# A change to a kernel

A Trainium2 kernel in Tile. Each change is traced through the code before it is run; then its result is given, and at the end why.

## The reference

~~~python
import numpy as np
import jax
import jax.numpy as jnp
def _softmax(x, axis=-1):
    return jax.nn.softmax(x, axis=axis)
def _gelu(x):
    return jax.nn.gelu(x, approximate=True)
def _silu(x):
    return jax.nn.silu(x)
def _sigmoid(x):
    return jax.nn.sigmoid(x)
def _layernorm(x, axis=-1, eps=1e-05):
    m = jnp.mean(x, axis=axis, keepdims=True)
    v = jnp.var(x, axis=axis, keepdims=True)
    return (x - m) / jnp.sqrt(v + eps)
def _scatter_add(tgt, idx, src, axis=0):
    return tgt.at[idx].add(src)
def _segment_sum(src, seg, n):
    return jax.ops.segment_sum(src, seg, n)
kernel_name = 'mk_sandwich_d1_jaxref_r4_da796e'
def setup_inputs(seed: int=0):
    np.random.seed(seed)
    _w = jnp.asarray
    def _L0_attn_setup():
        import jax, jax.numpy as jnp
        import numpy as np
        N_HEAD = 16
        N_EMBED = 512
        N_BLOCK = 512
        THETA = 10000.0
        def _rope_cos_sin(n_head, head_dim):
            freqs = THETA ** (-(jnp.arange(0, head_dim, 2, dtype=jnp.float32) / head_dim))
            t = jnp.arange(n_head, dtype=jnp.float32)
            ang = jnp.outer(t, freqs)
            return (jnp.cos(ang)[None, :, None, :], jnp.sin(ang)[None, :, None, :])
        def _apply_rope(x, cos, sin):
            B, H, T, hd = x.shape
            xp = x.reshape(B, H, T, hd // 2, 2)
            a, b = (xp[..., 0], xp[..., 1])
            out = jnp.stack([a * cos - b * sin, a * sin + b * cos], axis=-1)
            return out.reshape(B, H, T, hd)
        key = jax.random.key(seed)
        ks = jax.random.split(key, 5)
        E = N_EMBED
        x = jax.random.normal(ks[0], (2, 512, E), dtype=jnp.float32)
        s = 1.0 / np.sqrt(E)
        w_attn = jax.random.normal(ks[1], (E, 3 * E), dtype=jnp.float32) * s
        b_attn = jnp.zeros((3 * E,), dtype=jnp.float32)
        w_proj = jax.random.normal(ks[2], (E, E), dtype=jnp.float32) * s
        b_proj = jnp.zeros((E,), dtype=jnp.float32)
        return {'x': x, 'w_attn': w_attn, 'b_attn': b_attn, 'w_proj': w_proj, 'b_proj': b_proj}
    _L0_attn_in = _L0_attn_setup()
    def _L0_ffn_setup():
        import jax, jax.numpy as jnp
        import numpy as np
        EPS = 1e-06
        Q_B = 128.0
        def layer_norm(x):
            mean = jnp.mean(x, axis=-1, keepdims=True)
            var = jnp.var(x, axis=-1, keepdims=True)
            return (x - mean) / jnp.sqrt(var + EPS)
        def absmax_quant(x):
            gamma = jnp.max(jnp.abs(x), axis=-1, keepdims=True)
            x_hat = jnp.clip(x * Q_B / gamma, -Q_B + EPS, Q_B - EPS)
            return x_hat * gamma / Q_B
        def ternarize_weights(w):
            gamma = jnp.mean(jnp.abs(w))
            return jnp.sign(jnp.round(w / (gamma + EPS))) * gamma
        def bitlinear(x, w):
            xn = layer_norm(x)
            x_hat = xn + jax.lax.stop_gradient(absmax_quant(xn) - xn)
            w_hat = w + jax.lax.stop_gradient(ternarize_weights(w) - w)
            return jnp.einsum('bsd,od->bso', x_hat, w_hat)
        key = jax.random.key(seed)
        k1, k2, k3 = jax.random.split(key, 3)
        B, S, D = (4, 512, 512)
        x = jax.random.normal(k1, (B, S, D), dtype=jnp.float32)
        w_fc = jax.random.normal(k2, (4 * D, D), dtype=jnp.float32) / np.sqrt(D)
        w_proj = jax.random.normal(k3, (D, 4 * D), dtype=jnp.float32) / np.sqrt(4 * D)
        return {'x': x, 'w_fc': w_fc, 'w_proj': w_proj}
    _L0_ffn_in = _L0_ffn_setup()
    _d = {'L0_attn_x': _L0_attn_in['x'], 'L0_attn_w_attn': _L0_attn_in['w_attn'], 'L0_attn_b_attn': _L0_attn_in['b_attn'], 'L0_attn_w_proj': _L0_attn_in['w_proj'], 'L0_attn_b_proj': _L0_attn_in['b_proj'], 'L0_ffn_w_fc': _L0_ffn_in['w_fc'], 'L0_ffn_w_proj': _L0_ffn_in['w_proj']}
    _x0 = _d['L0_attn_x']
    _d['L0_attn_x'] = jax.random.normal(jax.random.fold_in(jax.random.key(seed), 1), (8, 512, 512), dtype=_x0.dtype)
    del _x0
    return _d
def reference(L0_attn_x, L0_attn_w_attn, L0_attn_b_attn, L0_attn_w_proj, L0_attn_b_proj, L0_ffn_w_fc, L0_ffn_w_proj):
    def _L0_attn_ref(x, w_attn, b_attn, w_proj, b_proj):
        import jax, jax.numpy as jnp
        import numpy as np
        N_HEAD = 16
        N_EMBED = 512
        N_BLOCK = 512
        THETA = 10000.0
        def _rope_cos_sin(n_head, head_dim):
            freqs = THETA ** (-(jnp.arange(0, head_dim, 2, dtype=jnp.float32) / head_dim))
            t = jnp.arange(n_head, dtype=jnp.float32)
            ang = jnp.outer(t, freqs)
            return (jnp.cos(ang)[None, :, None, :], jnp.sin(ang)[None, :, None, :])
        def _apply_rope(x, cos, sin):
            B, H, T, hd = x.shape
            xp = x.reshape(B, H, T, hd // 2, 2)
            a, b = (xp[..., 0], xp[..., 1])
            out = jnp.stack([a * cos - b * sin, a * sin + b * cos], axis=-1)
            return out.reshape(B, H, T, hd)
        B, T, E = x.shape
        H = N_HEAD
        hd = E // H
        qkv = x @ w_attn + b_attn
        q, k, v = jnp.split(qkv, 3, axis=-1)
        q = q.reshape(B, T, H, hd).transpose(0, 2, 1, 3)
        k = k.reshape(B, T, H, hd).transpose(0, 2, 1, 3)
        v = v.reshape(B, T, H, hd).transpose(0, 2, 1, 3)
        cos, sin = _rope_cos_sin(H, hd)
        q = _apply_rope(q, cos, sin)
        k = _apply_rope(k, cos, sin)
        scores = jnp.einsum('bhtd,bhsd->bhts', q, k)
        causal = jnp.tril(jnp.ones((T, T), dtype=bool))
        scores = jnp.where(causal[None, None], scores, jnp.float32(-jnp.inf))
        attn = jax.nn.softmax(scores, axis=-1) * E ** (-0.5)
        o = jnp.einsum('bhts,bhsd->bhtd', attn, v)
        o = o.transpose(0, 2, 1, 3).reshape(B, T, E)
        return o @ w_proj + b_proj
    def _L0_ffn_ref(x, w_fc, w_proj):
        import jax, jax.numpy as jnp
        import numpy as np
        EPS = 1e-06
        Q_B = 128.0
        def layer_norm(x):
            mean = jnp.mean(x, axis=-1, keepdims=True)
            var = jnp.var(x, axis=-1, keepdims=True)
            return (x - mean) / jnp.sqrt(var + EPS)
        def absmax_quant(x):
            gamma = jnp.max(jnp.abs(x), axis=-1, keepdims=True)
            x_hat = jnp.clip(x * Q_B / gamma, -Q_B + EPS, Q_B - EPS)
            return x_hat * gamma / Q_B
        def ternarize_weights(w):
            gamma = jnp.mean(jnp.abs(w))
            return jnp.sign(jnp.round(w / (gamma + EPS))) * gamma
        def bitlinear(x, w):
            xn = layer_norm(x)
            x_hat = xn + jax.lax.stop_gradient(absmax_quant(xn) - xn)
            w_hat = w + jax.lax.stop_gradient(ternarize_weights(w) - w)
            return jnp.einsum('bsd,od->bso', x_hat, w_hat)
        h = bitlinear(x, w_fc)
        h = jax.nn.gelu(h, approximate=False)
        return bitlinear(h, w_proj)
    x = L0_attn_x
    x = x + _layernorm(_L0_attn_ref(_layernorm(x, axis=-1), L0_attn_w_attn, L0_attn_b_attn, L0_attn_w_proj, L0_attn_b_proj), axis=-1)
    x = x + _layernorm(_L0_ffn_ref(_layernorm(x, axis=-1), L0_ffn_w_fc, L0_ffn_w_proj), axis=-1)
    return x
_drawn_inputs = setup_inputs
def setup_inputs(seed=0):
    import zlib
    import numpy as np
    out = dict(_drawn_inputs(seed))
    spreads = {'L0_attn_b_attn': (0.0, 0.1), 'L0_attn_b_proj': (0.0, 0.1)}
    factors = {}
    for name, (base, spread) in spreads.items():
        noise = np.random.default_rng([zlib.crc32(name.encode()), seed]).standard_normal(out[name].shape)
        drawn = base * np.exp(spread * noise) if base else spread * noise
        out[name] = jnp.asarray(drawn.astype(out[name].dtype))
    for name, factor in factors.items():
        out[name] = (out[name] * factor).astype(out[name].dtype)
    return out
~~~

## The kernel

This version passes the check below. Parts that the changes do not touch are left out, as marked.

~~~python
from contextlib import ExitStack
import concourse.bass as bass
import concourse.tile as tile
from concourse import mybir
from concourse.bass import ts
from concourse.masks import make_causal_mask, make_identity
from concourse._compat import with_exitstack
F32 = mybir.dt.float32
F32R = mybir.dt.float32r
F16 = mybir.dt.float16
BF16 = mybir.dt.bfloat16
I32 = mybir.dt.int32
AF = mybir.ActivationFunctionType
ALU = mybir.AluOpType
AX = mybir.AxisListType
PSUM = bass.MemoryType.PSUM
DRAM = bass.MemoryType.DRAM
P = 128
N_HEAD = 16
HD = 32
THETA = 10000.0
EPS_LN = 1e-5
EPS_BIT = 1e-6
Q_B = 128.0
Q_S = 32768.0
MASKED = -float(2.0**100)
EXP_SHIFT = 5.5
KR = 3 * HD
KM = KR + 8
@with_exitstack
def block_kernel(
    ctx: ExitStack,
    tc: tile.TileContext,
# ... lines 34 to 37 left out
    b_proj: bass.AP,
    w_fcT: bass.AP,
    w_outT: bass.AP,
    rope: bass.AP,
    out: bass.AP,
):
    nc = tc.nc
    B, T, E = x.shape
    FF = w_fcT.shape[1]
    NT = T // P
    NE = E // P
    NF = FF // P
    NG = N_HEAD // 4
    NPAIR = N_HEAD // 2
# ... lines 52 to 68 stand in the diff
        return ps_mm.tile([P, 512], F32, tag="mm", name="mm")
    def sc_tile():
        return ps_sc.tile([P, 2, 512], F32, tag="sc", name="sc")
    def tiny(n=1, name="tiny"):
        return small.tile([P, n], F32, tag=f"{name}{n}", name=name)
    def f(ap):
# ... lines 75 to 80 stand in the diff
    make_causal_mask(nc, mask_b, mask_val=MASKED)
    ones = const.tile([P, P], F32)
    nc.gpsimd.memset(ones, 1.0)
    mhalf = const.tile([P, 1], F32)
    nc.gpsimd.memset(mhalf, -0.5)
    shift = const.tile([P, 1], F32)
    nc.gpsimd.memset(shift, EXP_SHIFT)
    def inv_sqrt(dst, var, eps):
        nc.gpsimd.tensor_scalar(dst, var, eps, None, ALU.add)
        nc.gpsimd.tensor_tensor(dst, dst, mhalf, ALU.pow)
    def stats(*rows):
        st = small.tile([P, 4, 6], F32, tag="st", name="st")
        mv = tiny(2, "mv")
        for j, r in enumerate(rows):
            nc.vector.bn_stats(st[:, j, :], r)
        nc.vector.bn_aggr(mv, st[:, : len(rows), :])
        return mv
    def split(dst_hi, dst_lo, src):
        nc.scalar.copy(dst_hi, src)
        nc.vector.tensor_tensor(dst_lo, src, f(dst_hi), ALU.subtract)
    def transpose4(rows):
        tr = mm_tile()
        for k in range(NE):
            nc.tensor.transpose(tr[:, ts(k, P)], rows[:, ts(k, P)], ident)
        return tr
    brow = hp_.tile([1, 2 * E], F32, tag="h", name="brow")
    nc.sync.dma_start(out=brow, in_=b_attn[None, : 2 * E])
    cs = x1p.tile([P, 2, E // 2], F32, tag="x1", name="cs")
# ... lines 109 to 112 left out
    def rotate(dst, w, c, s, eng):
        np_, n = w.shape[0], w.shape[1]
# ... lines 115 to 117 left out
        m = w.shape[2] // 2
        c = c[:np_, None, :].to_broadcast([np_, n, m])
        s = s[:np_, None, :].to_broadcast([np_, n, m])
        t1, t2 = (
            rowp.tile([P, n, m], F32, tag="row", name=f"rope{k}") for k in range(2)
        )
        eng.tensor_tensor(t1[:np_], a, c, ALU.mult)
        eng.tensor_tensor(t2[:np_], bb, s, ALU.mult)
        eng.tensor_tensor(dv[:, :, :, 0], t1[:np_], t2[:np_], ALU.subtract)
        t3, t4 = (
            rowp.tile([P, n, m], F32, tag="row", name=f"rope{k}") for k in range(2)
        )
        eng.tensor_tensor(t3[:np_], a, s, ALU.mult)
        eng.tensor_tensor(t4[:np_], bb, c, ALU.mult)
        eng.tensor_tensor(dv[:, :, :, 1], t3[:np_], t4[:np_], ALU.add)
    brot = srcp.tile([1, 2, E], F32, tag="src", name="brot")
# ... lines 134 to 136 left out
    bqk_ps = mm_tile()
    for s in range(2):
        for g in range(NG):
            n = s * NG + g
            nc.tensor.matmul(
                bqk_ps[:, n : n + 1], brot[0:1, s, ts(g, P)], ones[0:1, 0:1], start=True, stop=True
            )
    bqk = const.tile([P, 2 * NG], F32)
    nc.vector.tensor_copy(bqk, bqk_ps[:, : 2 * NG])
# ... lines 146 to 148 left out
    def keep(key, wt):
        w_dram[key] = dram.tile([P, 1024], F32, tag=f"wd{key}", name="wd")
        nc.sync.dma_start(out=w_dram[key], in_=f(wt))
# ... lines 152 to 156 left out
    def qk_weights(b, s, g):
        key = f"{'qk'[s]}{g}"
        if b:
            wt = weights(key)
        else:
            w = x1p.tile([P, NE, P], F32, tag="x1", name="wraw")
            nc.sync.dma_start(out=w, in_=wr[:, :, s * E + g * P : s * E + (g + 1) * P])
            rot = x1p.tile([P, NE, P], F32, tag="x1", name="rot")
            at = slice(g * P // 2, (g + 1) * P // 2)
# ... lines 166 to 172 left out
    vs = x1p.tile([P, E], F32, tag="x1", name="vs")
    bvs = const.tile([P, E], F32)
    vinv = const.tile([P, NE], F32)
    def v_scales():
# ... lines 177 to 199 left out
        nc.vector.tensor_scalar(inv, ex, 2.0**-14, None, ALU.mult)
        vi = mm_tile()
        for k in range(NE):
            nc.tensor.matmul(
                vi[:, k : k + 1], inv[0:1, ts(k, P)], ones[0:1, 0:1], start=True, stop=True
            )
        nc.vector.tensor_copy(vinv, vi[:, :NE])
    def v_weights(b, half):
        keys = [f"v{half}{h}" for h in range(2)]
        if b:
            wts = [weights(key) for key in keys]
        else:
            if half == 0:
                v_scales()
            w = hp_.tile([P, NE, 256], F32, tag="h", name="wraw")
            at = slice(half * 256, (half + 1) * 256)
            nc.sync.dma_start(out=w, in_=wr[:, :, 2 * E + half * 256 : 2 * E + (half + 1) * 256])
            nc.vector.tensor_tensor(
                w, w, vs[:, None, at].to_broadcast([P, NE, 256]), ALU.mult
            )
            w = w.rearrange("p c f -> p (c f)")
            wts = [w_tile() for _ in range(2)]
            nc.scalar.copy(wts[0], w)
            nc.vector.tensor_tensor(wts[1], w, f(wts[0]), ALU.subtract)
            for key, wt in zip(keys, wts):
                keep(key, wt)
        return [wt.rearrange("p (k f) -> p k f", k=NE) for wt in wts]
    bp_bc = const.tile([P, E], F32)
    nc.sync.dma_start(out=bp_bc, in_=b_proj.partition_broadcast(P))
    wph = const.tile([P, NE, E], F32R)
    wpl = const.tile([P, NE, E], F32R)
    def proj_weights():
        raw = hp_.tile([P, NE, E], F32, tag="h", name="wpraw")
        nc.sync.dma_start(out=raw, in_=w_proj.rearrange("(c p) f -> p c f", p=P))
        for k in range(NE):
            nc.vector.tensor_scalar(raw[:, k, :], raw[:, k, :], vinv[:, k : k + 1], None, ALU.mult)
        nc.scalar.copy(wph, raw)
        nc.vector.tensor_tensor(wpl, raw, f(wph), ALU.subtract)
    wfc = const.tile([P, NE, FF], BF16)
    wout = const.tile([P, NF, E], BF16)
    gqs = {}
    def ternarize(src, dst, n):
        dst = dst.rearrange("p c f -> p (c f)")
        total = dst.shape[1]
        piece = 2048
        nump = total // piece
        per = piece // src.shape[2] if src.shape[2] < piece else 1
        def load(i):
            t = hp_.tile([P, piece], F32, tag="h", name="tw")
            nc.sync.dma_start(
                out=t.rearrange("p (c f) -> p c f", c=per), in_=src[:, i * per : (i + 1) * per, :]
            )
            return t
        sums = const.tile([P, nump], F32, tag=f"tsum{n}", name="tsum")
        for i in range(nump):
            t = load(i)
            nc.scalar.activation(t, t, AF.Abs, accum_out=sums[:, i : i + 1])
            yield
        psum = const.tile([P, 1], F32, tag=f"tps{n}", name="tps")
        nc.vector.tensor_reduce(psum, sums, AX.X, ALU.add)
        tot = mm_tile()
        nc.tensor.matmul(tot[:, 0:1], ones, psum, start=True, stop=True)
        inv_n = 1.0 / (P * total)
        half = const.tile([P, 1], F32, tag=f"thalf{n}", name="thalf")
        nhalf = const.tile([P, 1], F32, tag=f"tnhalf{n}", name="tnhalf")
        gq = const.tile([P, 1], F32, tag=f"tgq{n}", name="tgq")
        nc.vector.tensor_scalar(half, tot[:, 0:1], inv_n, EPS_BIT, ALU.mult, ALU.add)
        nc.vector.tensor_scalar(half, half, 0.5, None, ALU.mult)
        nc.vector.tensor_scalar(nhalf, half, -1.0, None, ALU.mult)
        nc.vector.tensor_scalar(gq, tot[:, 0:1], inv_n, 1.0 / Q_S, ALU.mult, ALU.mult)
        gqs[n] = gq
# ... lines 271 to 277 stand in the diff
                    dst[:, ts(2 * i + j, piece // 2)], tj, half, neg, ALU.is_gt, ALU.subtract
                )
            yield
    NST = 3
    stacks = [const.tile([KM, 2, 2, T], F32R, tag=f"st{n}", name="st") for n in range(NST)]
# ... lines 283 to 289 stand in the diff
        const.tile([P, N_HEAD // 2, 2 * HD + 1], F16, tag=f"vt{n}", name="vt") for n in range(2 * NT)
    ]
    for t in vts:
# ... lines 293 to 309 stand in the diff
            xT = xTs[b]
            w = v_weights(b, half)
            for c in range(NT):
                vt = vts[half * NT + c]
                ps = mm_tile()
                n = 0
                for hw, hx in PASSES:
                    for k in range(NE):
                        nc.tensor.matmul(
                            ps[:, :256],
                            xT[hx][:, k, ts(c, P)],
                            w[hw][:, k, :],
                            start=(n == 0),
# ... lines 323 to 329 stand in the diff
                    bvs[:, ts(half, 256)].rearrange("p (h d) -> p h d", d=HD),
                    ALU.add,
                )
                hi = vt[:, :, 0:HD]
                nc.vector.tensor_copy(hi, v)
                nc.gpsimd.tensor_tensor(vt[:, :, HD : 2 * HD], v, hi, ALU.subtract)
                yield
# ... lines 337 to 342 stand in the diff
            n = 0
            for hw, hx in PASSES:
                for k in range(NE):
                    nc.tensor.matmul(
# ... lines 347 to 358 stand in the diff
            rows = slice((u % 2 * 2 + j) * HD, (u % 2 * 2 + j + 1) * HD)
            for n, sl in enumerate((slice(1, 3), slice(1, 4, 2), slice(0, 3, 2))):
                nc.sync.dma_start(out=f(st[ts(n, HD), j, :, :]), in_=f(src[rows, sl, :]))
        yield
    def maxima(u):
        st, nmx = stacks[u % NST], nmxs[u % 2]
        nm = small.tile([P, NT, 2], F32, tag="nmax", name="nmax")
        for i in range(NT):
            n = (i + 1) * P
            sc = sc_tile()
            for j in range(2):
                nc.tensor.matmul(
                    sc[:, j, : max(n, 256)],
                    st[0:KR, j, 0, ts(i, P)],
                    st[0:KR, j, 1, : max(n, 256)],
                    start=True,
                    stop=False,
                )
# ... lines 377 to 393 stand in the diff
        halves = probs[u] = []
        def exps(ps, shape):
            p = pp.tile([P, *shape], F32, tag="p", name="p")
# ... lines 397 to 404 stand in the diff
                dst, st[:, j, 1, ts(c, P)], st[:, j, 0, q0 * P :], start=True, stop=False
            )
        for j in range(2):
            ps = sc_tile()
            for c in range(2):
                key_block(ps[:, c, : T - c * P], j, c, c)
                nc.tensor.matmul(ps[:, c, :P], mask_b, ident_b, start=False, stop=True)
            flat = ps.rearrange("p c q -> p (c q)")
            halves.append(exps(flat[:, : 7 * P], [7 * P]))
            yield
        ps = sc_tile()
        for j in range(2):
            key_block(ps[:, j, : 2 * P], j, 3, 2)
            nc.tensor.matmul(ps[:, j, P : 2 * P], mask_b, ident_b, start=False, stop=True)
            key_block(ps[:, j, 2 * P :], j, 2, 2)
            nc.tensor.matmul(ps[:, j, 2 * P : 3 * P], mask_b, ident_b, start=False, stop=True)
        halves.append(exps(ps[:, :, P:], [2, 3 * P]))
        yield
    def weighted(u):
        b, p = divmod(u, NPAIR)
        halves = probs.pop(u)
        if p % 2 == 0:
            ons[b, p // 2] = act1.tile([P, NT, P], F32, tag="on", name="on")
        on = ons[b, p // 2]
# ... lines 429 to 435 stand in the diff
                    for half in range(2):
                        if c < 2:
                            t = halves[j][half]
                            at = i * P if c == 0 else (3 + i) * P
                        else:
                            t = halves[2][half][:, j, :]
                            at = 0 if c == 3 else (i - 1) * P
                        blocks.append((t[:, at : at + P], vt[c][:, h, :]))
                for n, (pt, v) in enumerate(blocks):
                    nc.tensor.matmul(
                        o[:, i, :], pt, v, start=(n == 0), stop=(n == len(blocks) - 1)
                    )
            rs = tiny(NT, "rs")
            nc.vector.reciprocal(rs, o[:, :, 2 * HD])
            os_ = small.tile([P, NT, HD], F32, tag="os", name="os", bufs=2)
            nc.vector.tensor_reduce(
                os_,
                o[:, :, : 2 * HD].rearrange("p i (a d) -> p i d a", a=2),
                AX.X,
                ALU.add,
            )
            nc.vector.scalar_tensor_tensor(
                on[:, :, ts(h % 4, HD)],
                os_,
                float(E) ** -0.5,
                rs[:, :, None].to_broadcast([P, NT, HD]),
                ALU.mult,
                ALU.mult,
            )
            yield
    def gather(b, g):
        on = ons.pop((b, g))
        tr = mm_tile()
        for i in range(NT):
            nc.tensor.transpose(tr[:, ts(i, P)], on[:, i, :], ident)
        oT = oTs[b, g] = [act1.tile([P, T], F32R, tag=f"oT{g}{h}", name="oT") for h in range(2)]
        split(oT[0], oT[1], tr)
        yield
    def norm_coeffs(mv, scale=None):
        nm, r = tiny(name="nm"), tiny(name="r")
        nc.gpsimd.tensor_scalar(nm, mv[:, 0:1], -1.0, None, ALU.mult)
        if scale is None:
            inv_sqrt(r, mv[:, 1:2], EPS_LN)
        else:
            nc.gpsimd.tensor_scalar(r, mv[:, 1:2], scale, scale, ALU.mult, ALU.mult)
            inv_sqrt(r, r, EPS_LN)
            nc.gpsimd.tensor_scalar(r, r, scale, None, ALU.mult)
        return nm, r
    def project(b, i):
        ps = mm_tile()
        n = 0
        for w, half in ((wph, 0), (wpl, 0), (wph, 1)):
            for k in range(NE):
                nc.tensor.matmul(
                    ps,
                    oTs[b, k][half][:, ts(i, P)],
                    w[:, k, :],
                    start=(n == 0),
# ... lines 494 to 499 stand in the diff
        nc.gpsimd.tensor_scalar(y, y, nm, r, ALU.add, ALU.mult)
        x1 = x1p.tile([P, E], F32, tag="x1", name="x1")
        nc.sync.dma_start(out=x1, in_=x[b, ts(i, P), :])
# ... lines 503 to 524 stand in the diff
        nc.vector.tensor_reduce(top, xs, AX.X, ALU.max, apply_absolute_value=True)
        r1, v2, sc = tiny(name="r1"), tiny(name="v2"), tiny(name="fsc")
        inv_sqrt(r1, mv[:, 1:2], EPS_LN)
        nc.gpsimd.tensor_scalar(v2, mv[:, 1:2], r1, r1, ALU.mult, ALU.mult)
# ... lines 529 to 547 stand in the diff
            nc.scalar.activation(
                h[:, ts(o2, 1024)],
                ps.rearrange("p a f -> p (a f)"),
                AF.Gelu,
                scale=sc,
                accum_out=hsum[:, o2 : o2 + 1],
            )
# ... lines 555 to 659 stand in the diff
    L0_attn_b_attn,
    L0_attn_w_proj,
    L0_attn_b_proj,
    L0_ffn_w_fc,
    L0_ffn_w_proj,
):
    import concourse.bacc as bacc
    import numpy as np
    from concourse.bass_utils import run_bass_kernel_spmd
    freqs = np.float32(THETA) ** -(np.arange(0, HD, 2, dtype=np.float32) / np.float32(HD))
    angles = np.outer(np.arange(N_HEAD, dtype=np.float32), freqs).reshape(-1)
    rope = np.stack([np.cos(angles), np.sin(angles)]).astype(np.float32)
    given = {
        "x": np.asarray(L0_attn_x),
        "w_attn": np.asarray(L0_attn_w_attn),
        "b_attn": np.asarray(L0_attn_b_attn),
        "w_proj": np.asarray(L0_attn_w_proj),
        "b_proj": np.asarray(L0_attn_b_proj),
        "w_fcT": np.asarray(L0_ffn_w_fc).T,
        "w_outT": np.asarray(L0_ffn_w_proj).T,
        "rope": rope,
    }
    nc = bacc.Bacc("TRN2", target_bir_lowering=False, num_devices=1)
    arrays, args = {}, []
    for name, a in given.items():
        a = np.ascontiguousarray(a)
        arrays[f"in_{name}"] = a
        args.append(
            nc.dram_tensor(
                f"in_{name}", a.shape, mybir.dt.from_np(a.dtype), kind="ExternalInput"
# ... lines 690 to 696 stand in the diff
~~~

## The check

Each version is built for the chip and then run in the instruction-level simulator with its race detector on. The run must end, and the outputs must be finite and agree with the reference within bounds. A version can fail by a data race, a semaphore race, a deadlock, NaN or inf, wrong values, a read of memory that it has not written, or a refusal by the build. The simulator fills memory that was never written with NaN and refuses most reads of bytes that still belong to an earlier tile. Tile gives a tile its slot at its first write; tiles of one tag take their slots in the order in which the code first writes them, while other ready work may be reordered; a deadlock over slots is found when the kernel is built. The race detector takes semaphore waits and drains, with what follows from them, as order. Queue order serves between TensorE's matmuls and transposes, except in the row-tile case below; on another engine it does not order a compute instruction's write after an earlier compute instruction's read, whatever the distance. It also counts as data races, when nothing orders them, two engines on one PSUM bank and 32-partition quadrant, reads included; two matmuls from different row tiles of one tiling mode into one bank and quadrant; and two Pool instructions in which different Q7 cores both read or both write the same 16 partitions, the cores being counted from each operand's start partition. A wait on an engine's compute instruction covers its earlier compute instructions. Most reads of SBUF or PSUM bytes last written under another tensor's name are refused, padding included.

## Change 1, to the kernel above

~~~diff
--- before.py
+++ after.py
@@ -52,17 +52,16 @@
     const = ctx.enter_context(tc.tile_pool(name="const", bufs=1))
     dram = ctx.enter_context(tc.tile_pool(name="dram", bufs=1, space=DRAM))
     wp_ = ctx.enter_context(tc.tile_pool(name="wp_", bufs=3))
-    x1p = ctx.enter_context(tc.tile_pool(name="x1p", bufs=5))
+    x1p = ctx.enter_context(tc.tile_pool(name="x1p", bufs=4))
     act1 = ctx.enter_context(tc.tile_pool(name="act1", bufs=1))
     srcp = ctx.enter_context(tc.tile_pool(name="srcp", bufs=1))
     hp_ = ctx.enter_context(tc.tile_pool(name="hp", bufs=1))
     pp = ctx.enter_context(tc.tile_pool(name="pp", bufs=2))
     rowp = ctx.enter_context(tc.tile_pool(name="rowp", bufs=4))
     tp = ctx.enter_context(tc.tile_pool(name="tp", bufs=2))
-    small = ctx.enter_context(tc.tile_pool(name="small", bufs=4))
+    small = ctx.enter_context(tc.tile_pool(name="small", bufs=3))
     ps_sc = ctx.enter_context(tc.tile_pool(name="ps_sc", bufs=2, space=PSUM))
-    ps_mm = ctx.enter_context(tc.tile_pool(name="ps_mm", bufs=3, space=PSUM))
-    ps_o = ctx.enter_context(tc.tile_pool(name="ps_o", bufs=1, space=PSUM))
+    ps_mm = ctx.enter_context(tc.tile_pool(name="ps_mm", bufs=4, space=PSUM))
     def row_tile():
         return rowp.tile([P, 512], F32, tag="row", name="row")
     def mm_tile():
@@ -75,6 +74,8 @@
         return ap.bitcast(F32)
     ident = const.tile([P, P], F32)
     make_identity(nc, ident)
+    ident_r = const.tile([P, P], F32R)
+    nc.vector.tensor_copy(ident_r, ident)
     ident_b = const.tile([P, P], BF16)
     make_identity(nc, ident_b)
     mask_b = const.tile([P, P], BF16)
@@ -271,7 +272,7 @@
         for i in range(nump):
             t = load(i)
             for j in range(2):
-                neg = hp_.tile([P, piece // 2], BF16, tag="junk", name="neg")
+                neg = tp.tile([P, piece // 2], BF16, tag="q0", name="neg")
                 tj = t[:, ts(j, piece // 2)]
                 nc.vector.tensor_scalar(neg, tj, nhalf, None, ALU.is_lt)
                 nc.vector.scalar_tensor_tensor(
@@ -283,7 +284,7 @@
     for st in stacks:
         for j in range(2):
             nc.gpsimd.memset(f(st[KR:KM, j, 1, :]), 1.0)
-    nmxs = [const.tile([P, NT * 17], F32R, tag=f"nmx{n}", name="nmx") for n in range(2)]
+    nmxs = [const.tile([P, KR + 64], F32R, tag=f"nmx{n}", name="nmx") for n in range(2)]
     for t in nmxs:
         nc.gpsimd.memset(f(t), 0.0)
     vts = [
@@ -293,17 +294,21 @@
         nc.gpsimd.memset(t[:, :, 2 * HD : 2 * HD + 1], 1.0)
     def prepare_x(b):
         xT = xTs[b] = [act1.tile([P, NE, T], F32R, tag=f"xT{h}", name="xT") for h in range(2)]
-        for c in range(NT):
-            xc = row_tile()
-            nc.sync.dma_start(out=xc, in_=x[b, ts(c, P), :])
-            mv = stats(xc)
-            r, nm = tiny(name="r"), tiny(name="nm")
-            inv_sqrt(r, mv[:, 1:2], EPS_LN)
-            nc.gpsimd.tensor_scalar(nm, mv[:, 0:1], -1.0, None, ALU.mult)
-            xn = row_tile()
-            nc.gpsimd.tensor_scalar(xn, xc, nm, r, ALU.add, ALU.mult)
-            tr = transpose4(xn).rearrange("p (k t) -> p k t", t=P)
-            split(xT[0][:, :, ts(c, P)], xT[1][:, :, ts(c, P)], tr)
+        xns = []
+        for c in range(NT + 2):
+            if c >= 2:
+                tr = transpose4(xns[c - 2]).rearrange("p (k t) -> p k t", t=P)
+                at = ts(c - 2, P)
+                split(xT[0][:, :, at], xT[1][:, :, at], tr)
+            if c < NT:
+                xn = row_tile()
+                nc.sync.dma_start(out=xn, in_=x[b, ts(c, P), :])
+                mv = stats(xn)
+                r, nm = tiny(name="r"), tiny(name="nm")
+                inv_sqrt(r, mv[:, 1:2], EPS_LN)
+                nc.gpsimd.tensor_scalar(nm, mv[:, 0:1], -1.0, None, ALU.mult)
+                nc.gpsimd.tensor_scalar(xn, xn, nm, r, ALU.add, ALU.mult)
+                xns.append(xn)
             yield
     PASSES = ((0, 0), (1, 0), (0, 1))
     def values(b, half):
@@ -323,7 +328,9 @@
                             stop=(n == 3 * NE - 1),
                         )
                         n += 1
-                v = rowp.tile([P, 8, HD], F32, tag="v", name="v", bufs=2)
+                        if n == 6:
+                            yield
+                v = rowp.tile([P, 8, HD], F32, tag="row", name="v")
                 nc.vector.tensor_tensor(
                     v,
                     ps[:, :256].rearrange("p (h d) -> p h d", d=HD),
@@ -337,6 +344,7 @@
     def queries_keys(b, g):
         xT = xTs[b]
         src = srcp.tile([P, 4, T], F32R, tag="src", name="src")
+        srcs[b * NPAIR + 2 * g] = srcs[b * NPAIR + 2 * g + 1] = src
         for s in range(2):
             w = qk_weights(b, s, g)
             ps = mm_tile()
@@ -347,12 +355,13 @@
                         ps, w[:, hw, k, :], xT[hx][:, k, :], start=(n == 0), stop=(n == 3 * NE - 1)
                     )
                     n += 1
+                    if n % 3 == 0 and n < 3 * NE:
+                        yield
             bias = bqk[:, s * NG + g : s * NG + g + 1]
             hi, lo = (src[:, 1, :], src[:, 0, :]) if s == 0 else (src[:, 2, :], src[:, 3, :])
             nc.scalar.activation(hi, ps, AF.Identity, bias=bias)
             nc.vector.scalar_tensor_tensor(lo, ps, bias, f(hi), ALU.add, ALU.subtract)
             yield
-        srcs[b * NPAIR + 2 * g] = srcs[b * NPAIR + 2 * g + 1] = src
     def stack(u):
         st, src = stacks[u % NST], srcs.pop(u)
         for j in range(2):
@@ -377,17 +386,17 @@
                 nc.tensor.matmul(sc[:, j, ts(i, P)], ident_b, mask_b, start=False, stop=True)
             nc.vector.tensor_reduce(nm[:, i, :], sc[:, :, :n], AX.X, ALU.max, negate=True)
             yield
-        v = nmx.rearrange("p (i s) -> p i s", s=17)
-        hi, lo = v[:, :, 0:9:8], v[:, :, 4:13:8]
-        nc.vector.tensor_copy(hi, nm)
-        nc.vector.tensor_tensor(lo, nm, f(hi), ALU.subtract)
-        tr = mm_tile()
-        for i in range(NT):
-            nc.tensor.transpose(tr[:16, ts(i, P)], f(nmx[:, ts(i, 16)]), ident)
-        mt = srcp.tile([16, T], F32R, tag="mt", name="mt", bufs=2)
-        nc.scalar.copy(mt, tr[:16, :])
+        d = nmx[:, KR:].rearrange("p (j s) -> p j s", s=32)
+        hi, lo = d[:, :, 0:28:9], d[:, :, 4:32:9]
+        nmT = nm.rearrange("p i j -> p j i")
+        nc.vector.tensor_copy(hi, nmT)
+        nc.vector.tensor_tensor(lo, nmT, f(hi), ALU.subtract)
         for j in range(2):
-            nc.sync.dma_start(out=f(st[KR:KM, j, 0, :]), in_=f(mt[8 * j : 8 * j + 8, :]))
+            tr = ps_mm.tile([P, T], F32R, tag="mm", name="mT")
+            for i in range(NT):
+                at = (j * NT + i) * 8
+                nc.tensor.transpose(tr[:KM, ts(i, P)], nmx[:, at : at + KM], ident_r)
+            nc.scalar.copy(st[KR:KM, j, 0, :], f(tr[KR:KM, :]))
         yield
     def probabilities(u):
         st = stacks[u % NST]
@@ -397,8 +406,8 @@
             hi = pp.tile([P, *shape], F16, tag="ph", name="ph", bufs=4)
             lo = pp.tile([P, *shape], F16, tag="pl", name="pl", bufs=4)
             nc.scalar.activation(p, ps, AF.Exp, bias=shift)
-            nc.vector.tensor_copy(hi, p)
-            nc.gpsimd.tensor_tensor(lo, p, hi, ALU.subtract)
+            nc.scalar.copy(hi, p)
+            (nc.gpsimd if len(shape) == 1 else nc.vector).tensor_tensor(lo, p, hi, ALU.subtract)
             return hi, lo
         def key_block(dst, j, c, q0):
             nc.tensor.matmul(
@@ -429,7 +438,7 @@
         vt = vts[p // 4 * NT : (p // 4 + 1) * NT]
         for j in range(2):
             h = (2 * p + j) % 8
-            o = ps_o.tile([P, NT, 2 * HD + 1], F32, tag="o", name="o")
+            o = ps_mm.tile([P, NT, 2 * HD + 1], F32, tag="mm", name="o")
             for i in range(NT):
                 blocks = []
                 for c in range(i + 1):
@@ -494,6 +503,8 @@
                     stop=(n == 3 * NE - 1),
                 )
                 n += 1
+                if n == 6:
+                    yield
         y = row_tile()
         nc.vector.tensor_tensor(y, ps, bp_bc, ALU.add)
         nm, r = norm_coeffs(stats(y))
@@ -503,22 +514,30 @@
         nc.gpsimd.tensor_tensor(x1, x1, y, ALU.add)
         x1s[b, i] = x1
         yield
-    def quantised_T(rows, top):
+    def scale_of(top):
         s = tiny(name="qs")
         nc.vector.reciprocal(s, top)
-        nc.gpsimd.tensor_scalar(s, s, Q_S, None, ALU.mult)
+        nc.vector.tensor_scalar(s, s, Q_S, None, ALU.mult)
+        return s
+    def quantised_T(rows, s):
+        n = rows.shape[1] // P
+        q = [tp.tile([P, n * P], F16, tag=f"q{h}", name="q") for h in range(2)]
+        qT = [
+            tp.tile([P, n, P], F16, tag=f"qT{n}{h}", name="qT", bufs=1 if n == NE else 2)
+            for h in range(2)
+        ]
         nc.vector.tensor_scalar(rows, rows, s, Q_S, ALU.mult, ALU.min)
-        for o in range(rows.shape[1] // 512):
-            tr = transpose4(rows[:, ts(o, 512)]).rearrange("p (k t) -> p k t", t=P)
-            hT = [tp.tile([P, NE, P], F16, tag=f"hT{h}", name="hT") for h in range(2)]
-            nc.scalar.copy(hT[0], tr)
-            nc.vector.scalar_tensor_tensor(hT[1], tr, -Q_S, hT[0], ALU.max, ALU.subtract)
-            yield hT
-    def feed_forward(b, c):
-        x1 = x1s.pop((b, c))
+        nc.scalar.copy(q[0], rows)
+        nc.vector.scalar_tensor_tensor(q[1], rows, -Q_S, q[0], ALU.max, ALU.subtract)
+        for h in range(2):
+            nc.sync.dma_start_transpose(out=qT[h], in_=q[h])
+        return qT
+    ff = {}
+    def ff_front(b, c):
+        x1 = x1s[b, c]
         mv = stats(x1)
         nm = tiny(name="nm")
-        nc.gpsimd.tensor_scalar(nm, mv[:, 0:1], -1.0, None, ALU.mult)
+        nc.vector.tensor_scalar(nm, mv[:, 0:1], -1.0, None, ALU.mult)
         xs = row_tile()
         nc.gpsimd.tensor_scalar(xs, x1, nm, 1.0, ALU.add, ALU.mult)
         top = tiny(name="top")
@@ -529,19 +548,23 @@
         inv_sqrt(v2, v2, EPS_BIT)
         nc.gpsimd.tensor_scalar(sc, top, r1, v2, ALU.mult, ALU.mult)
         nc.gpsimd.tensor_scalar(sc, sc, gqs[0], None, ALU.mult)
-        (xsT,) = list(quantised_T(xs, top))
+        ff[b, c] = [quantised_T(xs, scale_of(top)), sc]
         yield
+    def ff_expand(b, c):
+        xsT, sc = ff.pop((b, c))
         h = hp_.tile([P, FF], F32, tag="h", name="h")
         hsum = tiny(2, "hsum")
+        pss = []
         for o2 in range(2):
             ps = sc_tile()
+            pss.append(ps)
             for o1 in range(2):
                 o = 2 * o2 + o1
                 for n in range(2 * NE):
                     nc.tensor.matmul(
                         ps[:, o1, :],
-                        xsT[n % 2][:, n // 2, :],
-                        wfc[:, n // 2, ts(o, 512)],
+                        xsT[n // NE][:, n % NE, :],
+                        wfc[:, n % NE, ts(o, 512)],
                         start=(n == 0),
                         stop=(n == 2 * NE - 1),
                     )
@@ -555,105 +578,130 @@
             yield
         nm = tiny(name="hnm")
         nc.vector.tensor_scalar(nm, hsum[:, 0:1], hsum[:, 1:2], -1.0 / FF, ALU.add, ALU.mult)
-        hsq = tiny(2, "hsq")
+        hsq, htop = tiny(2, "hsq"), tiny(2, "htop")
         for o2 in range(2):
-            nc.gpsimd.tensor_scalar(h[:, ts(o2, 1024)], h[:, ts(o2, 1024)], nm, 1.0, ALU.add, ALU.mult)
+            hh = h[:, ts(o2, 1024)]
+            nc.gpsimd.tensor_scalar(hh, hh, nm, 1.0, ALU.add, ALU.mult)
+            nc.vector.tensor_reduce(
+                htop[:, o2 : o2 + 1], hh, AX.X, ALU.max, apply_absolute_value=True
+            )
         for o2 in range(2):
-            junk = hp_.tile([P, 1024], BF16, tag="junk", name="junk")
+            junk = tp.tile([P, 1024], BF16, tag="q0", name="junk")
             nc.scalar.activation(
                 junk, h[:, ts(o2, 1024)], AF.Square, accum_out=hsq[:, o2 : o2 + 1]
             )
         top = tiny(name="htop")
-        nc.vector.tensor_reduce(top, h, AX.X, ALU.max, apply_absolute_value=True)
+        nc.vector.tensor_reduce(top, htop, AX.X, ALU.max)
+        s = scale_of(top)
         r, sc = tiny(name="hr"), tiny(name="hsc")
         nc.gpsimd.tensor_scalar(r, hsq[:, 0:1], hsq[:, 1:2], 1.0 / FF, ALU.add, ALU.mult)
         inv_sqrt(r, r, EPS_BIT)
         nc.gpsimd.tensor_scalar(sc, top, r, gqs[1], ALU.mult, ALU.mult)
         yield
-        ps = ps_o.tile([P, E], F32, tag="o", name="y")
-        for o, hT in enumerate(quantised_T(h, top)):
-            for n in range(2 * NE):
-                k = n // 2
-                nc.tensor.matmul(
-                    ps,
-                    hT[n % 2][:, k, :],
-                    wout[:, o * NE + k, :],
-                    start=(o == 0 and n == 0),
-                    stop=(o == 3 and n == 2 * NE - 1),
-                )
-            yield
+        hTs = []
+        for o2 in range(2):
+            hTs.append(quantised_T(h[:, ts(o2, 1024)], s))
+            yield
+        ff[b, c] = [hTs, sc]
+    def ff_contract(b, c):
+        hTs, sc = ff.pop((b, c))
+        ps = mm_tile()
+        n = 0
+        for o2, hT in enumerate(hTs):
+            for half in range(2):
+                for k in range(NF // 2):
+                    nc.tensor.matmul(
+                        ps,
+                        hT[half][:, k, :],
+                        wout[:, o2 * NF // 2 + k, :],
+                        start=(n == 0),
+                        stop=(n == 2 * NF - 1),
+                    )
+                    n += 1
+                    if n % 4 == 0:
+                        yield
         nm, r = norm_coeffs(stats(ps), sc)
         y = row_tile()
         nc.vector.tensor_scalar(y, ps, nm, r, ALU.add, ALU.mult)
-        nc.gpsimd.tensor_tensor(y, y, x1, ALU.add)
+        nc.gpsimd.tensor_tensor(y, y, x1s.pop((b, c)), ALU.add)
         nc.sync.dma_start(out=out[b, ts(c, P), :], in_=y)
         yield
-    def merge(*threads):
-        left = [[0, n, list(gens)] for n, gens in threads if n]
-        while left:
-            t = min(left, key=lambda t: (t[0] + 0.5) / t[1])
-            while t[2]:
-                try:
-                    next(t[2][0])
-                    t[0] += 1
-                    break
-                except StopIteration:
-                    t[2].pop(0)
-            else:
-                left.remove(t)
-    def part(gen, n):
-        for _ in range(n):
-            try:
-                next(gen)
-            except StopIteration:
-                return
-            yield
+    def step(gen):
+        return next(gen, None)
     def run(*gens):
-        merge((1, gens))
+        for gen in gens:
+            for _ in gen:
+                pass
+    def weave(main, fill):
+        n = 0
+        for k, m in enumerate(main):
+            step(m)
+            while n * len(main) < (k + 1) * len(fill):
+                step(fill[n])
+                n += 1
     xTs, srcs, probs, ons, oTs, x1s = {}, {}, {}, {}, {}, {}
     NU = B * NPAIR
-    run(prepare_x(0), queries_keys(0, 0), stack(0), stack(1), values(0, 0))
-    proj_weights()
-    run(maxima(0))
-    for u in range(NU + NPAIR + 2):
-        b, p = divmod(u, NPAIR)
-        threads = []
-        if u + 1 < NU:
-            threads.append((5, [maxima(u + 1)]))
-        if u < NU:
-            threads.append((3, [probabilities(u)]))
-        if 1 <= u <= NU:
-            pb, pp_ = divmod(u - 1, NPAIR)
-            threads.append((3, [weighted(u - 1)] + ([gather(pb, pp_ // 2)] if pp_ % 2 else [])))
-        prep = []
-        if b < B:
-            if p % 2 == 0 and p < 6:
-                prep += [queries_keys(b, p // 2 + 1), stack(u + 2)]
-            if p == 3:
-                prep.append(values(b, 1))
-        if b + 1 < B:
-            if p == 5:
-                prep.append(prepare_x(b + 1))
-            if p == 6:
-                prep += [queries_keys(b + 1, 0), stack(u + 2)]
-            if p == 7:
-                prep.append(values(b + 1, 0))
-        if p % 2 and u + 2 < NU:
-            prep.insert(0, stack(u + 2))
-        if p == 1 and 0 < b <= B:
-            prep += [project(b - 1, i) for i in range(NT)]
-        threads.append((4, prep))
-        if u < 4:
-            if u % 2 == 0:
-                w3 = (w_fcT, w_outT)[u // 2].rearrange("(c p) f -> p c f", p=P)
-                ternary = ternarize(w3, (wfc, wout)[u // 2], u // 2)
-            threads.append((4, [part(ternary, 4)]))
-        if u >= NPAIR + 2:
+    def body():
+        run(prepare_x(0), queries_keys(0, 0), queries_keys(0, 1), stack(0), stack(1), values(0, 0))
+        proj_weights()
+        pending = maxima(0)
+        for _ in range(NT):
+            step(pending)
+        idle = iter(())
+        for u in range(NU + NPAIR + 2):
+            b, p = divmod(u, NPAIR)
+            here = b < B
+            M, pending = pending, maxima(u + 1) if u + 1 < NU else idle
+            S = pending
+            A = probabilities(u) if here else idle
+            W = weighted(u - 1) if 1 <= u <= NU else idle
+            G = gather(*divmod((u - 3) // 2, NG)) if p % 2 and 2 < u <= NU + 1 else idle
+            if u + 2 < NU:
+                run(stack(u + 2))
+            fill = []
+            if here and p == 0:
+                fill += [values(b, 1)] * 8
+            if here and p in (1, 3):
+                fill += [queries_keys(b, (p + 3) // 2)] * 8
+            if b + 1 < B:
+                if p in (5, 7):
+                    fill += [queries_keys(b + 1, (p - 5) // 2)] * 8
+                if p == 3:
+                    X1 = prepare_x(b + 1)
+                if p == 4:
+                    fill += [X1] * 4
+                if p == 6:
+                    fill += [values(b + 1, 0)] * 8
+            P0 = idle
+            if 0 < b <= B:
+                if p == 1:
+                    P0 = project(b - 1, 0)
+                if p == 2:
+                    for i in range(1, NT):
+                        fill += [project(b - 1, i)] * 2
+            if u < 4:
+                if u % 2 == 0:
+                    w3 = (w_fcT, w_outT)[u // 2].rearrange("(c p) f -> p c f", p=P)
+                    ternary = ternarize(w3, (wfc, wout)[u // 2], u // 2)
+                fill += [ternary] * 4
             fb, n = divmod(u - NPAIR - 2, NPAIR)
-            if n % 2 == 0:
-                ffn = feed_forward(fb, n // 2)
-            threads.append((5, [part(ffn, 5)]))
-        merge(*threads)
+            X = ff_expand(fb, n // 2) if fb >= 0 and n % 2 == 0 else idle
+            C = ff_contract(fb, n // 2) if fb >= 0 and n % 2 else idle
+            weave([M, X, X], [])
+            if fb >= 0 and n % 2 and n < NPAIR - 1:
+                run(ff_front(fb, n // 2 + 1))
+            weave([S, S, G, S, S, P0, P0, A, W, A, W, A], fill)
+            run(P0)
+            if p == 1 and 0 < b <= B:
+                run(ff_front(b - 1, 0))
+            if p == 3 and b + 1 < B:
+                weave([X1, X1], [])
+            weave([C] * 8, [])
+            run(X, C)
+            for gen in fill:
+                run(gen)
+    with tc.manual_schedule(engines={mybir.EngineType.PE}):
+        body()
 def kernel(
     L0_attn_x,
     L0_attn_w_attn,
@@ -690,7 +738,7 @@
             ).ap()
         )
     args.append(nc.dram_tensor("out", given["x"].shape, F32, kind="ExternalOutput").ap())
-    with tile.TileContext(nc) as tc:
+    with tile.TileContext(nc, schedule_with_timeline_sim=True) as tc:
         block_kernel(tc, *args)
     r = run_bass_kernel_spmd(nc, [arrays], core_ids=[0])
     return r.results[0]["out"]
~~~

### Trace

1. The hunks in the diff's order.
 - Pools: `x1p` goes from 5 to 4 slots and `small` from 4 to 3; `ps_o` is dropped and `ps_mm` becomes 4.
 - `ident_r` is a new F32R identity. `neg` moves to tag `q0` of `tp`, and `nmx` grows to 160 columns.
 - `prepare_x` is pipelined by two chunks and normalises in place.
 - `values`, `queries_keys` and `project` yield in the middle of an accumulation; `v` moves to tag `row`. `srcs` is filled at the start of `queries_keys`.
 - `maxima` builds its eight rows by transposes at columns `at : at + KM` instead of DMA.
 - `exps` changes engines, and `o` moves to tag `mm`.
 - The feed-forward is split into front, expand and contract, with DMA transposes into `qT`.
 - `merge` becomes `weave`, with new placements for every generator and manual PE order.

2. PSUM. `ps_sc` has two slots of two banks and `ps_mm` has four of one bank: 8 banks. `o` takes 4·65·4 = 1040 bytes, and `mT` 512·4 = 2048. Both fit a bank.

3. SBUF in bytes per partition.
 - Constants: 90048, made of `stacks` 24576, `wfc` and `wout` 32768, `wph` and `wpl` 16384, `vts` 8448, `nmx` 1280 and small ones.
 - `wp_` 12288 (if one tag of 4096), `x1p` 8192, `act1` 34816, `src` 8192, `h` 8192, `pp` 21504, `row` 8192.
 - `tp`: q 8192, qT4 2048, qT8 8192.
 - `small`: about 2944.
 
 The total is about 212800 against about 208 KiB. That fits narrowly; left-out lines could hold further tags, so the sum cannot be made exact.

4. The `maxima` rows. Do they land where the old DMA put them? `d` has 32 columns per j; `hi` goes to 0, 9, 18, 27 and `lo` to 4, 13, 22, 31. The window for (j, i) starts at (4j+i)·8, so its columns 96..103 are `d` columns 8i..8i+7 of j. Only 9i and 9i+4 are nonzero there, which become rows 96+i and 100+i. The last window ends at 56+104 = 160, the tile's width. The memset zeroes the rest. Input, identity and output are all F32R, and the copy starts at partition 96 on both sides. This closes.

5. Slots of tag `src` (one). The prelude runs `queries_keys(0, 1)` before `stack(0)`. Can the second `src` wait for ever? Its first write needs the first `src` released, which needs the DMAs of `stack(0)` and `stack(1)`. Those need only the first `src` and the stacks, and sit on another queue, so other ready work can proceed. In the loop `queries_keys(b, 2)` at p=1 comes after `stack(u + 2)` read the older tile, and p=3, 5, 7 follow the same pattern.

6. Slots of `x1` (4). At startup `cs` and `vs` persist, leaving two for `wraw` and `rot`. Later, at p=1, `project(b-1, 0)` adds one while chunk 3 of the earlier batch is held until C; at p=2 three more make four. No shortage.

7. Slots of `mm`. Open across yields are one fill generator and P0 at most; C runs after them. `o`, `tr` and `mT` are drained inside their own step. Four suffice. For `ph` (4): three from u-1 plus the first A; the first W frees `halves[0]` for the second A, the second W frees more for the third. It closes.

8. `on` and `oT`. At u=3, G is `gather` of (0, 0), placed before the first W, which creates the next `on`. At p=1 G gathers (b-1, 3) before P0 projects. `oT` is rewritten from p=3, after the projections of p=2. The order holds.

9. Stack timing. `stack(u + 2)` writes slot (u-1)%3, last read by `probabilities(u - 1)` in the earlier iteration. `maxima` takes 4 steps as S and the fifth as M, before A. This closes too.

10. `xT` and `vts`, the buffers rewritten each batch. `prepare_x(b+1)` first writes `xT` at p=4, after `queries_keys(b, 3)` at p=3. `values(b+1, 0)` at p=6 writes `vts[0..3]`, last read by `weighted` of pair 3 at p=4. What of `vts[4..7]`? The change issues them at p=0: `if here and p == 0: fill += [values(b, 1)] * 8`. Their reader is `vt = vts[p // 4 * NT : (p // 4 + 1) * NT]`, used for pairs 4..7, and `W = weighted(u - 1)` runs pair 7 of batch b-1 at u = 8b, which is p=0.

11. Run u=8. W is `weighted(7)`, batch 0 pair 7, reading `vts[4:8]`. `fill` is eight steps of `values(1, 1)`; main has 12 entries with W at 8 and 10. The loop `while n * len(main) < (k + 1) * len(fill)` steps fill at k=0 (0<8) and k=1 (12<16), then 24<32 at k=3, 36<40 at k=4, 48<56 at k=6, 60<64 at k=7. So six steps are issued before the first W. Two steps make one chunk, so `vts[4]`, `vts[5]` and `vts[6]` already carry batch 1. At k=9 and k=10 the last two steps follow; k=9's is issued before the second W and k=10's after it.

12. Does anything keep the old values? `vts` are persistent `const` tiles without a second slot, and `weighted` is a generator whose matmuls are issued only at its step. Dependencies follow issue order, so those matmuls wait for the new writes and read batch 1's V. At u=0, W is idle, so batch 0's write is harmless. The last batch's pair 7 runs at u=64, where `here` is false, and is spared.

13. Size. For batches 0 to 6, heads 14 and 15 (64 of 512 attention columns) multiply probabilities by another batch's V in key blocks 0..2. The result is finite and passes through the projection and layernorm into `x1` at a sizeable fraction of unit scale.

14. Feed-forward. `ff_front` fills `ff` one iteration before `ff_expand`; `qT8` has two slots for the two halves; transposed chunk k holds columns k·128.., matching `wout[:, o2 * 8 + k, :]`. Both `start` and `stop` span 32 matmuls. No fault appears here.

15. Weighing. The space sum is near the limit and the `src` order unusual, but neither shows a failure. The overwrite of `vts[4..6]` before `weighted` of pair 7 is fixed by the issue order on every schedule, is ordered (no race), and gives finite wrong numbers. The forecast is wrong values.

Verdict before the run: it gives wrong values (chance of passing: 6 in 100).

### Result

The version gave wrong values.

~~~text
output 0 (8, 512, 512): relative error 9.679e-02 (under 2e-2 is asked for); farthest at (5, 133, 314): -0.7717825174331665 for -1.9873608350753784
~~~

## Trying a fix

Steps 10 to 13 found this fault. Element (5, 133, 314) lies in batch 5, one of batches 0 to 6, and query 133 reads key blocks 0 and 1, both overwritten. `values(b, 1)` must come after `weighted` of pair 7 at p=0, yet before `xT` changes at p=4.

~~~diff
--- before.py
+++ after.py
@@ -660,5 +660,5 @@
                 run(stack(u + 2))
             fill = []
-            if here and p == 0:
+            if here and p == 2:
                 fill += [values(b, 1)] * 8
             if here and p in (1, 3):
~~~

At p=2 pair 7 of the earlier batch has been read, pair 4 first reads `vts[4..7]` at p=5, and `xT` still holds batch b. The eight steps precede the projections in `fill`, so one accumulation there is open at a time. At u=2 the `h` tile comes before those of `ternarize`, as at u=0. No space is added. The remaining risk is a smaller numerical fault that the first one hid. Chance of passing: 90 in 100.

The patched version passed the check.

The run confirms the cure; it was not made on a chip. At p=2, W is pair 1, reading `vts[0:4]`, so the write has no pending reader of `vts[4:8]`. From batch 1 on, `fill` is now empty at p=0, and p=2 carries fourteen steps for those batches. `values(b + 1, 0)` at p=6 needs no mending: pair 3 has been read at p=4.

## Why change 1 failed

Rule, from the code: `vts` holds persistent `const` tiles with no second slot, so a reader sees the last write traced before it; Tile orders the accesses but keeps no old copy. Before the change `values(b, 1)` stood under `if p == 3:`, where `weighted(u - 1)` is pair 2 and reads `vts[0:4]`. A chip would read the wrong values too, because the overwrite is in the program's own dataflow.

The trace in hindsight. Steps 10 to 13 decided it, and they hold.

The total of 212800 bytes in step 3 adds up, but rests on a guessed 12288 for `wp_`, as that step says. Step 6's startup count leans on left-out lines using `cs` and `vs`.

The failing version was built and ran to its end, which settles the space doubt of step 3 and the slot waits of steps 5 to 7; the patched version passed with the same tiles. Step 1 omits `schedule_with_timeline_sim=True`, without effect on the finding.

To carry over. When a software-pipelined loop moves the writer of a single-buffered tile to another iteration, list which batch and pair each delayed reader, here `weighted(u - 1)`, handles there, and check that the old contents' last reader is issued before the new write and the new contents' first reader after it.
